# A change to a kernel

A Trainium2 kernel in raw Bass. Each change is traced through the code before it is run; then its result is given, and at the end why.

## The inputs

The reference program's inputs, by name, type and shape:

~~~text
r_dense_x: float32 [2048, 128]
ids: int32 [2048, 26]
tbl_0: float32 [12500, 128]
tbl_1: float32 [1250, 128]
tbl_2: float32 [12500, 128]
tbl_3: float32 [125000, 128]
tbl_4: float32 [12500, 128]
tbl_5: float32 [12500, 128]
tbl_6: float32 [1000, 128]
tbl_7: float32 [12500, 128]
tbl_8: float32 [1000, 128]
tbl_9: float32 [1250, 128]
tbl_10: float32 [12500, 128]
tbl_11: float32 [1000, 128]
tbl_12: float32 [1000, 128]
tbl_13: float32 [1000, 128]
tbl_14: float32 [1000, 128]
tbl_15: float32 [1250, 128]
tbl_16: float32 [1250, 128]
tbl_17: float32 [1250, 128]
tbl_18: float32 [1250, 128]
tbl_19: float32 [1250, 128]
tbl_20: float32 [1250, 128]
tbl_21: float32 [1000, 128]
tbl_22: float32 [1000, 128]
tbl_23: float32 [1250, 128]
tbl_24: float32 [1000, 128]
tbl_25: float32 [1000, 128]
W_top1: float32 [479, 512]
b_top1: float32 [512]
W_top2: float32 [512, 256]
b_top2: float32 [256]
W_top3: float32 [256, 1]
~~~

## The kernel

This version passes the check below.

~~~python
from contextlib import ExitStack
import numpy as np
import concourse.bass as bass
from concourse import mybir
from concourse.alu_op_type import AluOpType as ALU
ACT = mybir.ActivationFunctionType
F32 = mybir.dt.float32
F32R = mybir.dt.float32r
I32 = mybir.dt.int32
P = 128
B = 2048
D = 128
F = 26
TILES = B // P
CT = 2
CHUNKS = TILES // CT
CS = CT * P
Q = 32
QUADS = P // Q
ONE_HOT = [6, 8, 11, 12, 13, 14, 21, 22, 24, 25]
GATHERED = [f for f in range(F) if f not in ONE_HOT]
NO, NG = len(ONE_HOT), len(GATHERED)
ROWS = 1000
KT = 8
assert ROWS <= KT * P
DENSE = 26
ORDER = GATHERED + [DENSE] + ONE_HOT
NF = F + 1
GROUP = 4
GROUPS = [list(range(g, min(g + GROUP, NG))) for g in range(0, NG, GROUP)]
NGR = len(GROUPS)
GS = NF - 1
ROW_BUFS = 3
PK = (NF - 1) // 2
PAIRS = PK * NF
ZT = [(s, min(P, PAIRS - s)) for s in range(0, PAIRS, P)]
NZ = len(ZT)
FULL = sum(n == P for _, n in ZT)
H1, H2 = 512, 256
T1, T2 = H1 // P, H2 // P
MLP_USES = T1 + T2 + 1
RING = 16
UNITS = NO * KT
HALF = NO // 2
assert PAIRS == NF * (NF - 1) // 2 and KT % 2 == 0
LP = NO // 2
LB = 3
PU = 2 * KT
assert NO % 2 == 0 and RING == PU
PARTS = 2
LEAD = (0, 4, 12, 20, 32)
LAST = (CHUNKS - 1) * MLP_USES
def build(nc, t_, out):
    ctx = ExitStack()
    with ctx:
        def sb(name, shape, dt=F32):
            return ctx.enter_context(nc.sbuf_tensor(name, shape, dt))
        def pb(name, shape):
            return ctx.enter_context(nc.psum_tensor(name, shape, F32))
        def sem(name):
            return ctx.enter_context(nc.semaphore(name))
        gather_ids = sb("gather_ids", [P, TILES, NG], I32)
        rows = [sb(f"rows{b}", [P, NG, D]) for b in range(ROW_BUFS)]
        xt = sb("xt", [P, CS, NF])
        dense_x = sb("dense_x", [P, CS])
        ids = [sb(f"ids{h}", [P, HALF, CS], I32) for h in range(2)]
        ids_from = sb("ids_from", [P, NO, CS])
        onehot = sb("onehot", [P, RING, CS], F32R)
        table = sb("table", [P, NO, 2, KT, D], F32R)
        first_i = sb("first_i", [P, 1], I32)
        first = sb("first", [P, 1])
        ident = sb("ident", [P, P])
        lower = sb("lower", [P, PK, PK])
        zs = sb("zs", [P, GS, Q])
        packed = [sb(f"packed{t}", [P, PK, NF]) for t in range(CT)]
        zt = sb("zt", [P, NZ + 1, CS])
        h1 = sb("h1", [P, T1, CS])
        h2 = sb("h2", [P, T2, CS])
        w1 = sb("w1", [P, NZ + 1, H1])
        w2 = sb("w2", [P, T1, H2])
        cols = sb("cols", [P, T1 + T2 + T2])
        y = sb("y", [P, TILES])
        raw = [b[:, a:a + n, :].rearrange("p a s -> p (a s)").rearrange("p (k d) -> p k d", k=KT)
               for b, a, n in ((h1, 0, T1), (zt, 0, NZ + 1), (w1, 0, 2), (w1, 2, 2), (w2, 0, T1))]
        RAWS = len(raw)
        ps_lk = [pb(f"ps_lk{i}", [P, 2, CS]) for i in range(LB)]
        ps_tr = pb("ps_tr", [P, 512])
        ps_gram = pb("ps_gram", [P, Q, Q])
        ps_mlp = pb("ps_mlp", [P, 512])
        ps_zt = pb("ps_zt", [P, 512])
        s_gids = sem("s_gids")
        s_ids = [sem(f"s_ids{h}") for h in range(2)]
        s_from = sem("s_from")
        s_densex = sem("s_densex")
        s_densez = sem("s_densez")
        s_rows = [[sem(f"s_rows{b}_{g}") for g in range(NGR)] for b in range(ROW_BUFS)]
        s_raw = [sem(f"s_raw{j}") for j in range(NO)]
        s_w = sem("s_w")
        s_cols = sem("s_cols")
        s_out = sem("s_out")
        s_ident = sem("s_ident")
        s_const = sem("s_const")
        s_first = sem("s_first")
        s_high = sem("s_high")
        s_low = sem("s_low")
        s_unit = sem("s_unit")
        s_unit_used = sem("s_unit_used")
        s_tr = sem("s_tr")
        s_lk = sem("s_lk")
        s_turned = sem("s_turned")
        s_xdense = sem("s_xdense")
        s_go = sem("s_go")
        s_gpart = sem("s_gpart")
        s_zero = sem("s_zero")
        s_zs = sem("s_zs")
        s_pack1 = sem("s_pack1")
        s_packed = sem("s_packed")
        s_ztps = sem("s_ztps")
        s_zt = sem("s_zt")
        s_mlp = sem("s_mlp")
        s_act = sem("s_act")
        s_carrier = {e: sem(f"s_carrier_{e}") for e in ("dve", "pool", "sp")}
        def bank(c, i):
            return ps_lk[(c * LP + i) % LB]
        def mlp_bank(n):
            return (ps_mlp, ps_zt)[n % 2]
        def last1_bank(t, j):
            return ps_lk[j][:, 0, 0:P] if j < LB else (ps_tr, ps_mlp)[t][:, 0:P]
        def last2_bank(t, j):
            return ((ps_tr, ps_zt)[j][:, 0:P], ps_lk[j][:, 0, 0:P])[t]
        def last3_bank():
            return ps_lk[2][:, 0, :]
        block = ctx.enter_context(nc.Block())
        @block.sync
        def _(sp):
            def load_ids(c, h):
                if c > 0:
                    sp.wait_ge(s_from, (c - 1) * 2 + h + 1)
                    sp.sem_inc(s_carrier["sp"], 1)
                sp.dma_start(ids[h][:, :, :].rearrange("p a s -> p (a s)"),
                             t_["ids_onehot"][c * 2 + h:c * 2 + h + 1, :].to_broadcast([P, HALF * CS])
                             ).then_inc(s_ids[h], 16)
            def load_dense_x(c):
                if c > 0:
                    sp.wait_ge(s_xdense, c)
                    sp.sem_inc(s_carrier["sp"], 1)
                sp.dma_start(dense_x[:, :], t_["dense"][:, c * CS:(c + 1) * CS]).then_inc(s_densex, 16)
            def load_dense_z(c):
                if c > 0:
                    sp.wait_ge(s_mlp, (c - 1) * MLP_USES + T1)
                    sp.sem_inc(s_carrier["sp"], 1)
                sp.dma_start(zt[:, NZ, :], t_["dense"][:, c * CS:(c + 1) * CS]).then_inc(s_densez, 16)
            def load_raw(j):
                if j >= RAWS:
                    sp.wait_ge(s_low, j - RAWS + 1)
                sp.dma_start(raw[j % RAWS][:, :, :], t_[f"tbl_{ONE_HOT[j]}"].rearrange("(p k) d -> p k d", k=KT)
                             ).then_inc(s_raw[j], 16)
            sp.dma_start(gather_ids[:, :, :], t_["ids_gather"].rearrange("p (t f) -> p t f", t=TILES)).then_inc(s_gids, 16)
            load_ids(0, 0)
            for j in range(3):
                load_raw(j)
            load_ids(0, 1)
            for j in range(3, NO):
                load_raw(j)
            load_dense_x(0)
            for h in range(2):
                load_ids(1, h)
            sp.dma_start(cols[:, :], t_["cols"]).then_inc(s_cols, 16)
            sp.wait_ge(s_low, NO)
            load_dense_z(0)
            sp.dma_start(w1[:, 0:FULL, :], t_["w1"][0:FULL * P, :].rearrange("(k p) n -> p k n", p=P)).then_inc(s_w, 16)
            sp.dma_start(w1[0:ZT[-1][1], FULL, :], t_["w1"][FULL * P:PAIRS, :]).then_inc(s_w, 16)
            sp.dma_start(w1[:, NZ, :], t_["w1"][PAIRS:PAIRS + D, :]).then_inc(s_w, 16)
            sp.dma_start(w2[:, :, :], t_["W_top2"].rearrange("(k p) n -> p k n", p=P)).then_inc(s_w, 16)
            load_dense_x(1)
            for c in range(1, CHUNKS):
                if c + 1 < CHUNKS:
                    for h in range(2):
                        load_ids(c + 1, h)
                    load_dense_x(c + 1)
                load_dense_z(c)
            sp.wait_ge(s_act, LAST + CT * (T1 + T2) + 1)
            sp.dma_start(out.rearrange("(p t) o -> p (t o)", t=TILES), y[:, :]).then_inc(s_out, 16)
            sp.wait_ge(s_out, 16)
        @block.gpsimd
        def _(pool):
            def gather(n, g):
                for r in GROUPS[g]:
                    pool.indirect_dma_start(
                        rows[n % ROW_BUFS][:, r, :], None, t_[f"tbl_{GATHERED[r]}"],
                        bass.IndirectOffsetOnAxis(ap=gather_ids[:, n, r:r + 1], axis=0)
                    ).then_inc(s_rows[n % ROW_BUFS][g], 16)
            pool.iota(first_i[:, :], pattern=[[0, 1]], base=0, channel_multiplier=-KT).then_inc(s_const, 1)
            pool.memset(ident[:, :], 0.0).then_inc(s_ident, 1)
            pool.memset(lower[:, :, :], 1.0).then_inc(s_const, 1)
            pool.wait_ge(s_ident, 1)
            pool.affine_select(out=ident[:, :], in_=ident[:, :], compare_op=ALU.not_equal, fill=1.0,
                               base=0, pattern=[[-1, P]], channel_multiplier=1).then_inc(s_ident, 1)
            pool.wait_ge(s_const, 2)
            pool.affine_select(out=lower[:, :, :], in_=lower[:, :, :], compare_op=ALU.is_gt, fill=0.0,
                               base=1, pattern=[[1, PK], [-1, PK]], channel_multiplier=0).then_inc(s_const, 1)
            pool.wait_ge(s_gids, 16)
            for n in range(TILES):
                for h in range(2):
                    b = n * PARTS + h
                    if 0 < b < len(LEAD):
                        pool.wait_ge(s_unit_used, LEAD[b])
                    elif b >= len(LEAD):
                        pool.wait_ge(s_go, max(b - 2 * PARTS, 0) + 1)
                    gather(n, 2 * h)
                    gather(n, 2 * h + 1)
        @block.vector
        def _(dve):
            def make_units(c, lo, hi):
                for u in range(lo, hi):
                    j, k = divmod(u, KT)
                    if u % (HALF * KT) == 0:
                        dve.wait_ge(s_from, c * 2 + (j // HALF + 1))
                    if u % 2 == 0 and c * UNITS + u >= RING:
                        dve.wait_ge(s_unit_used, (c * UNITS + u - RING) // 2 + 1)
                    nc.vector.tensor_scalar(onehot[:, u % RING, :], ids_from[:, j, :],
                                            float(k), None, ALU.is_equal).then_inc(s_unit, 1)
            def pack(c, t):
                dve.wait_ge(s_gpart, (c * CT + t + 1) * PARTS)
                if c * CT + t > 0:
                    dve.wait_ge(s_packed, c * CT + t)
                    dve.sem_inc(s_carrier["dve"], 1)
                nc.vector.transpose(zs[:, :, :], ps_gram[:, :, 0:GS].rearrange("p s g -> p g s")).then_inc(s_zs, 1)
                dve.wait_ge(s_zs, c * CT + t + 1)
                if c > 0:
                    dve.wait_ge(s_ztps, (c - 1) * CT + t + 1)
                nc.vector.tensor_copy(packed[t][:, :, :], zs[:, GS - 1:GS - 1 - PK:-1, NF - 1::-1][:, :, 0:NF]
                                      ).then_inc(s_pack1, 1)
                dve.wait_ge(s_pack1, c * CT + t + 1)
                dve.sem_inc(s_carrier["dve"], 1)
                nc.vector.copy_predicated(packed[t][:, :, 0:PK], lower[:, :, :].bitcast(I32), zs[:, 0:PK, 0:PK]
                                          ).then_inc(s_packed, 1)
            nc.vector.memset(ps_gram[:, :, :], 0.0).then_inc(s_zero, 1)
            dve.wait_ge(s_const, 1)
            nc.vector.tensor_copy(first[:, :], first_i[:, :]).then_inc(s_first, 1)
            for j in range(NO):
                dve.wait_ge(s_high, j + 1)
                nc.vector.tensor_tensor(table[:, j, 1, :, :], raw[j % RAWS][:, :, :],
                                        table[:, j, 0, :, :].bitcast(F32), ALU.subtract).then_inc(s_low, 1)
                make_units(0, j * KT, (j + 1) * KT)
            dve.wait_ge(s_const, 3)
            make_units(1, 0, 2 * PU)
            pack(0, 0)
            make_units(1, 2 * PU, 4 * PU)
            pack(0, 1)
            for c in range(1, CHUNKS - 1):
                make_units(c, 4 * PU, UNITS)
                make_units(c + 1, 0, 2 * PU)
                pack(c, 0)
                make_units(c + 1, 2 * PU, 4 * PU)
                pack(c, 1)
            make_units(CHUNKS - 1, 4 * PU, UNITS)
            for t in range(CT):
                pack(CHUNKS - 1, t)
        @block.scalar
        def _(act):
            def high(j):
                act.wait_ge(s_raw[j], 16)
                nc.scalar.copy(table[:, j, 0, :, :], raw[j % RAWS][:, :, :]).then_inc(s_high, 1)
            def shift_ids(c, h):
                act.wait_ge(s_ids[h], (c + 1) * 16)
                if c > 0:
                    act.wait_ge(s_unit, (c - 1) * UNITS + (h + 1) * (HALF * KT))
                nc.scalar.activation(ids_from[:, h * HALF:(h + 1) * HALF, :], ids[h][:, :, :], ACT.Identity,
                                     bias=first[:, :]).then_inc(s_from, 1)
            def evac_pair(c, i):
                act.wait_ge(s_unit_used, (c * UNITS + (i + 1) * PU) // 2)
                nc.scalar.copy(xt[:, :, NG + 1 + 2 * i:NG + 3 + 2 * i].rearrange("p s f -> p f s"), bank(c, i)[:, :, :]
                               ).then_inc(s_lk, 1)
            def evac_dense(c):
                act.wait_ge(s_densex, (c + 1) * 16)
                nc.scalar.copy(xt[:, :, NG], dense_x[:, :]).then_inc(s_xdense, 1)
            def evac_group(c, t, g):
                act.wait_ge(s_tr, (c * CT + t) * NGR + g + 1)
                n, a = len(GROUPS[g]), GROUPS[g][0]
                nc.scalar.copy(xt[:, t * P:(t + 1) * P, a:a + n].rearrange("p s f -> p f s"),
                               ps_tr[:, 0:n * P].rearrange("p (f s) -> p f s", f=n)).then_inc(s_turned, 1)
            def evac_zt(c, t):
                act.wait_ge(s_ztps, c * CT + t + 1)
                nc.scalar.copy(zt[:, 0:FULL, t * P:(t + 1) * P],
                               ps_zt[:, 0:FULL * P].rearrange("p (k s) -> p k s", k=FULL))
                nc.scalar.copy(zt[0:ZT[-1][1], FULL, t * P:(t + 1) * P],
                               ps_zt[0:ZT[-1][1], FULL * P:(FULL + 1) * P]).then_inc(s_zt, 1)
            def relu1(m, j):
                act.wait_ge(s_mlp, m * MLP_USES + j + 1)
                nc.scalar.activation(h1[:, j, :], mlp_bank(j)[:, 0:CS], ACT.Relu, bias=cols[:, j:j + 1]
                                     ).then_inc(s_act, 1)
            def relu2(m, j):
                act.wait_ge(s_mlp, m * MLP_USES + T1 + j + 1)
                nc.scalar.activation(h2[:, j, :], mlp_bank(T1 + j)[:, 0:CS], ACT.Relu,
                                     bias=cols[:, T1 + j:T1 + j + 1]).then_inc(s_act, 1)
            def keep_y(m):
                act.wait_ge(s_mlp, m * MLP_USES + MLP_USES)
                nc.scalar.copy(y[:, m * CT:(m + 1) * CT], mlp_bank(T1 + T2)[:, 0:CT]).then_inc(s_act, 1)
            def last_relu1(t, j):
                act.wait_ge(s_mlp, LAST + t * T1 + j + 1)
                nc.scalar.activation(h1[:, j, t * P:(t + 1) * P], last1_bank(t, j), ACT.Relu, bias=cols[:, j:j + 1]
                                     ).then_inc(s_act, 1)
            def last_relu2(t, j):
                act.wait_ge(s_mlp, LAST + CT * T1 + t * T2 + j + 1)
                nc.scalar.activation(h2[:, j, t * P:(t + 1) * P], last2_bank(t, j), ACT.Relu,
                                     bias=cols[:, T1 + j:T1 + j + 1]).then_inc(s_act, 1)
            act.wait_ge(s_first, 1)
            shift_ids(0, 0)
            for j in range(3):
                high(j)
            shift_ids(0, 1)
            high(3)
            high(4)
            for i in range(LP):
                evac_pair(0, i)
                evac_group(0, i // NGR, i % NGR)
                if i < LP - 2:
                    high(5 + 2 * i)
                    if 6 + 2 * i < NO:
                        high(6 + 2 * i)
                elif i == LP - 2:
                    shift_ids(1, 0)
                    evac_dense(0)
            evac_group(0, 1, 1)
            shift_ids(1, 1)
            evac_group(0, 1, 2)
            evac_group(0, 1, 3)
            act.wait_ge(s_cols, 16)
            for c in range(1, CHUNKS):
                act.wait_ge(s_gpart, c * CT * PARTS)
                evac_pair(c, 0)
                evac_zt(c - 1, 0)
                evac_group(c, 0, 0 if c == 1 else 3)
                evac_pair(c, 1)
                if c > 1:
                    keep_y(c - 2)
                evac_dense(c)
                evac_zt(c - 1, 1)
                evac_pair(c, 2)
                if c == 1:
                    evac_group(c, 0, 1)
                if c + 1 < CHUNKS:
                    shift_ids(c + 1, 0)
                evac_pair(c, 3)
                evac_pair(c, 4)
                if c == 1:
                    evac_group(c, 0, 2)
                relu1(c - 1, 0)
                if c == 1:
                    evac_group(c, 0, 3)
                evac_group(c, 1, 0)
                relu1(c - 1, 1)
                evac_group(c, 1, 1)
                if c + 1 < CHUNKS:
                    shift_ids(c + 1, 1)
                relu1(c - 1, 2)
                evac_group(c, 1, 2)
                relu1(c - 1, 3)
                evac_group(c, 1, 3)
                relu2(c - 1, 0)
                if c + 1 < CHUNKS:
                    evac_group(c + 1, 0, 0)
                    evac_group(c + 1, 0, 1)
                relu2(c - 1, 1)
                if c + 1 < CHUNKS:
                    evac_group(c + 1, 0, 2)
            c = CHUNKS - 1
            evac_zt(c, 0)
            keep_y(c - 1)
            last_relu1(0, 0)
            last_relu1(0, 1)
            evac_zt(c, 1)
            last_relu1(0, 2)
            last_relu1(0, 3)
            for j in range(T1):
                last_relu1(1, j)
            for t in range(CT):
                for j in range(T2):
                    last_relu2(t, j)
            act.wait_ge(s_mlp, LAST + CT * (T1 + T2) + 1)
            nc.scalar.copy(y[:, c * CT:TILES], last3_bank()[:, 0:CT]).then_inc(s_act, 1)
        @block.tensor
        def _(pe):
            def lookup(c, i):
                if c * LP + i >= LB:
                    pe.wait_ge(s_lk, c * LP + i - LB + 1)
                for j in (2 * i, 2 * i + 1):
                    if c == 0:
                        pe.wait_ge(s_low, j + 1)
                    for k in range(KT):
                        u = j * KT + k
                        if c == 0 and k % 2 == 0:
                            pe.wait_ge(s_unit, u + 2)
                        elif k == 0:
                            pe.wait_ge(s_unit, c * UNITS + u + KT)
                        for part in range(2):
                            m = nc.tensor.matmul(bank(c, i)[:, j % 2, :], table[:, j, part, k, :],
                                                 onehot[:, u % RING, :],
                                                 start=(k == 0 and part == 0), stop=(k == KT - 1 and part == 1))
                        if k % 2 == 1:
                            m.then_inc(s_unit_used, 1)
            def turn(c, t, g):
                n = c * CT + t
                if n * NGR + g > 0:
                    pe.wait_ge(s_turned, n * NGR + g)
                pe.wait_ge(s_rows[n % ROW_BUFS][g], (n // ROW_BUFS + 1) * (16 * len(GROUPS[g])))
                for k, r in enumerate(GROUPS[g]):
                    i = nc.tensor.transpose(ps_tr[:, k * P:(k + 1) * P], rows[n % ROW_BUFS][:, r, :], ident[:, :])
                i.then_inc(s_tr, 1)
            def gram(c, t, part):
                if part == 0:
                    pe.wait_ge(s_lk, (c + 1) * LP)
                    pe.wait_ge(s_turned, (c * CT + t + 1) * NGR)
                    pe.wait_ge(s_xdense, c + 1)
                    if c * CT + t > 0:
                        pe.wait_ge(s_zs, c * CT + t)
                    else:
                        pe.wait_ge(s_zero, 1)
                for s in range(part * (Q // PARTS), (part + 1) * (Q // PARTS)):
                    for q in range(QUADS):
                        x = t * P + q * Q + s
                        i = nc.tensor.matmul(ps_gram[q * Q:q * Q + GS, s, 0:GS], xt[:, x, 0:GS],
                                             xt[:, x, 1:NF], start=True, stop=True)
                        if s == part * (Q // PARTS) + 4 and q == QUADS - 1:
                            i.then_inc(s_go, 1)
                i.then_inc(s_gpart, 1)
            def turn_pairs(c, t):
                pe.wait_ge(s_packed, c * CT + t + 1)
                if t > 0:
                    pe.wait_ge(s_zt, c * CT + t)
                elif c > 0:
                    pe.wait_ge(s_act, (c - 1) * MLP_USES + T1 + T2)
                flat = packed[t][:, :, :].rearrange("p k i -> p (k i)")
                for k, (a, n) in enumerate(ZT):
                    i = nc.tensor.transpose(ps_zt[0:n, k * P:(k + 1) * P], flat[:, a:a + n], ident[:, :])
                i.then_inc(s_ztps, 1)
            def layer1(m, j):
                if j == 0:
                    pe.wait_ge(s_zt, m * CT + CT)
                    pe.wait_ge(s_densez, m * 16 + 16)
                if j >= 2:
                    pe.wait_ge(s_act, m * MLP_USES + j - 1)
                elif j == 0 and m > 0:
                    pe.wait_ge(s_act, m * MLP_USES)
                for k in range(NZ + 1):
                    r = ZT[k][1] if k < NZ else D
                    i = nc.tensor.matmul(mlp_bank(j)[:, 0:CS], w1[0:r, k, j * P:(j + 1) * P], zt[0:r, k, :],
                                         start=(k == 0), stop=(k == NZ))
                i.then_inc(s_mlp, 1)
            def layer2(m, j):
                pe.wait_ge(s_act, m * MLP_USES + T1)
                for k in range(T1):
                    i = nc.tensor.matmul(mlp_bank(T1 + j)[:, 0:CS], w2[:, k, j * P:(j + 1) * P], h1[:, k, :],
                                         start=(k == 0), stop=(k == T1 - 1))
                i.then_inc(s_mlp, 1)
            def layer3(m):
                pe.wait_ge(s_act, m * MLP_USES + T1 + T2)
                for t in range(CT):
                    for k in range(T2):
                        i = nc.tensor.matmul(mlp_bank(T1 + T2)[:, t:t + 1], h2[:, k, t * P:(t + 1) * P],
                                             cols[:, T1 + T2 + k:T1 + T2 + k + 1], start=(k == 0), stop=(k == T2 - 1))
                i.then_inc(s_mlp, 1)
            def last1(t, j):
                if j == 0:
                    pe.wait_ge(s_zt, (CHUNKS - 1) * CT + t + 1)
                    pe.wait_ge(s_densez, CHUNKS * 16)
                if t > 0:
                    pe.wait_ge(s_act, LAST + min(j, LB - 1) + 1)
                for k in range(NZ + 1):
                    r = ZT[k][1] if k < NZ else D
                    i = nc.tensor.matmul(last1_bank(t, j), w1[0:r, k, j * P:(j + 1) * P], zt[0:r, k, t * P:(t + 1) * P],
                                         start=(k == 0), stop=(k == NZ))
                i.then_inc(s_mlp, 1)
            def last2(t, j):
                pe.wait_ge(s_act, LAST + (t + 1) * T1)
                for k in range(T1):
                    i = nc.tensor.matmul(last2_bank(t, j), w2[:, k, j * P:(j + 1) * P], h1[:, k, t * P:(t + 1) * P],
                                         start=(k == 0), stop=(k == T1 - 1))
                i.then_inc(s_mlp, 1)
            def last3():
                for t in range(CT):
                    pe.wait_ge(s_act, LAST + CT * T1 + (t + 1) * T2)
                    for k in range(T2):
                        i = nc.tensor.matmul(last3_bank()[:, t:t + 1], h2[:, k, t * P:(t + 1) * P],
                                             cols[:, T1 + T2 + k:T1 + T2 + k + 1], start=(k == 0), stop=(k == T2 - 1))
                i.then_inc(s_mlp, 1)
            pe.wait_ge(s_ident, 2)
            for i in range(LP):
                lookup(0, i)
                turn(0, i // NGR, i % NGR)
            gram(0, 0, 0)
            lookup(1, 0)
            gram(0, 0, 1)
            turn(0, 1, 1)
            lookup(1, 1)
            turn(0, 1, 2)
            lookup(1, 2)
            turn(0, 1, 3)
            gram(0, 1, 0)
            gram(0, 1, 1)
            for c in range(1, CHUNKS):
                turn_pairs(c - 1, 0)
                if c == 1:
                    turn(c, 0, 0)
                else:
                    turn(c, 0, 3)
                    layer3(c - 2)
                lookup(c, 3)
                turn_pairs(c - 1, 1)
                if c == 1:
                    turn(c, 0, 1)
                lookup(c, 4)
                if c == 1:
                    turn(c, 0, 2)
                    pe.wait_ge(s_cols, 16)
                    pe.wait_ge(s_w, 16 * 4)
                layer1(c - 1, 0)
                if c == 1:
                    turn(c, 0, 3)
                gram(c, 0, 0)
                if c + 1 < CHUNKS:
                    lookup(c + 1, 0)
                turn(c, 1, 0)
                layer1(c - 1, 1)
                turn(c, 1, 1)
                layer1(c - 1, 2)
                gram(c, 0, 1)
                turn(c, 1, 2)
                layer1(c - 1, 3)
                turn(c, 1, 3)
                if c + 1 < CHUNKS:
                    lookup(c + 1, 1)
                layer2(c - 1, 0)
                gram(c, 1, 0)
                if c + 1 < CHUNKS:
                    turn(c + 1, 0, 0)
                    lookup(c + 1, 2)
                    turn(c + 1, 0, 1)
                layer2(c - 1, 1)
                if c + 1 < CHUNKS:
                    turn(c + 1, 0, 2)
                gram(c, 1, 1)
            c = CHUNKS - 1
            turn_pairs(c, 0)
            layer3(c - 1)
            last1(0, 0)
            last1(0, 1)
            turn_pairs(c, 1)
            last1(0, 2)
            last1(0, 3)
            for j in range(T1):
                last1(1, j)
            for t in range(CT):
                for j in range(T2):
                    last2(t, j)
            last3()
def pair_row(a, b):
    f, g = min(a, b), max(a, b)
    return f * NF - f * (f + 1) // 2 + (g - f - 1)
def kernel(**inputs):
    import concourse.bacc as bacc
    from concourse.bass_utils import run_bass_kernel_spmd
    nc = bacc.Bacc("TRN2", target_bir_lowering=False, num_devices=1)
    x = {name: np.ascontiguousarray(a) for name, a in inputs.items()}
    slots = [(i, k) if i < k else (NF - 1 - i, NF - k) for k in range(1, PK + 1) for i in range(NF)]
    perm = [pair_row(ORDER[f], ORDER[g]) for f, g in slots] + list(range(PAIRS, PAIRS + D))
    arrays = {name: x[name] for name in ["W_top2"] + [f"tbl_{f}" for f in GATHERED]}
    for f in ONE_HOT:
        arrays[f"tbl_{f}"] = np.concatenate([x[f"tbl_{f}"], np.zeros((KT * P - ROWS, D), np.float32)])
    arrays["w1"] = x["W_top1"][perm]
    arrays["cols"] = np.ascontiguousarray(np.concatenate(
        [x["b_top1"].reshape(T1, P), x["b_top2"].reshape(T2, P), x["W_top3"].reshape(T2, P)]).T)
    ids = x["ids"].reshape(P, TILES, F)
    arrays["dense"] = np.ascontiguousarray(x["r_dense_x"].reshape(P, TILES, D).transpose(2, 1, 0)).reshape(D, B)
    arrays["ids_gather"] = np.ascontiguousarray(ids[:, :, GATHERED]).reshape(P, TILES * NG)
    arrays["ids_onehot"] = np.ascontiguousarray(
        ids[:, :, ONE_HOT].reshape(P, CHUNKS, CT, NO).transpose(1, 3, 2, 0)).reshape(CHUNKS * 2, HALF * CS)
    t_ = {n: nc.dram_tensor(f"in_{n}", a.shape, mybir.dt.from_np(a.dtype), kind="ExternalInput").ap()
          for n, a in arrays.items()}
    out = nc.dram_tensor("out_y", (B, 1), F32, kind="ExternalOutput").ap()
    build(nc, t_, out)
    r = run_bass_kernel_spmd(nc, [{f"in_{n}": a for n, a in arrays.items()}], core_ids=[0])
    return r.results[0]["out_y"]
~~~

## The check

Each version is built for the chip and then run in the instruction-level simulator with its race detector on. The run must end, and the outputs must be finite and agree with the reference within bounds. A version can fail by a data race, a semaphore race, a deadlock, NaN or inf, wrong values, a read of memory that it has not written, or a refusal by the build. The simulator fills memory that was never written with NaN and refuses most reads of bytes that still belong to an earlier tile.

## Change 1, to the kernel above

~~~diff
--- before.py
+++ after.py
@@ -64,11 +64,10 @@
         xt = sb("xt", [P, CS, NF])
         dense_x = sb("dense_x", [P, CS])
         ids = [sb(f"ids{h}", [P, HALF, CS], I32) for h in range(2)]
-        ids_from = sb("ids_from", [P, NO, CS])
         onehot = sb("onehot", [P, RING, CS], F32R)
         table = sb("table", [P, NO, 2, KT, D], F32R)
-        first_i = sb("first_i", [P, 1], I32)
-        first = sb("first", [P, 1])
+        own_i = sb("own_i", [P, KT], I32)
+        own = sb("own", [P, KT])
         ident = sb("ident", [P, P])
         lower = sb("lower", [P, PK, PK])
         zs = sb("zs", [P, GS, Q])
@@ -90,7 +89,6 @@
         ps_zt = pb("ps_zt", [P, 512])
         s_gids = sem("s_gids")
         s_ids = [sem(f"s_ids{h}") for h in range(2)]
-        s_from = sem("s_from")
         s_densex = sem("s_densex")
         s_densez = sem("s_densez")
         s_rows = [[sem(f"s_rows{b}_{g}") for g in range(NGR)] for b in range(ROW_BUFS)]
@@ -100,7 +98,7 @@
         s_out = sem("s_out")
         s_ident = sem("s_ident")
         s_const = sem("s_const")
-        s_first = sem("s_first")
+        s_own = sem("s_own")
         s_high = sem("s_high")
         s_low = sem("s_low")
         s_unit = sem("s_unit")
@@ -135,7 +133,7 @@
         def _(sp):
             def load_ids(c, h):
                 if c > 0:
-                    sp.wait_ge(s_from, (c - 1) * 2 + h + 1)
+                    sp.wait_ge(s_unit, (c - 1) * UNITS + (h + 1) * (HALF * KT))
                     sp.sem_inc(s_carrier["sp"], 1)
                 sp.dma_start(ids[h][:, :, :].rearrange("p a s -> p (a s)"),
                              t_["ids_onehot"][c * 2 + h:c * 2 + h + 1, :].to_broadcast([P, HALF * CS])
@@ -190,7 +188,7 @@
                         rows[n % ROW_BUFS][:, r, :], None, t_[f"tbl_{GATHERED[r]}"],
                         bass.IndirectOffsetOnAxis(ap=gather_ids[:, n, r:r + 1], axis=0)
                     ).then_inc(s_rows[n % ROW_BUFS][g], 16)
-            pool.iota(first_i[:, :], pattern=[[0, 1]], base=0, channel_multiplier=-KT).then_inc(s_const, 1)
+            pool.iota(own_i[:, :], pattern=[[1, KT]], base=0, channel_multiplier=KT).then_inc(s_const, 1)
             pool.memset(ident[:, :], 0.0).then_inc(s_ident, 1)
             pool.memset(lower[:, :, :], 1.0).then_inc(s_const, 1)
             pool.wait_ge(s_ident, 1)
@@ -215,11 +213,11 @@
                 for u in range(lo, hi):
                     j, k = divmod(u, KT)
                     if u % (HALF * KT) == 0:
-                        dve.wait_ge(s_from, c * 2 + (j // HALF + 1))
+                        dve.wait_ge(s_ids[j // HALF], (c + 1) * 16)
                     if u % 2 == 0 and c * UNITS + u >= RING:
                         dve.wait_ge(s_unit_used, (c * UNITS + u - RING) // 2 + 1)
-                    nc.vector.tensor_scalar(onehot[:, u % RING, :], ids_from[:, j, :],
-                                            float(k), None, ALU.is_equal).then_inc(s_unit, 1)
+                    nc.vector.tensor_scalar(onehot[:, u % RING, :], ids[j // HALF][:, j % HALF, :],
+                                            own[:, k:k + 1], None, ALU.is_equal).then_inc(s_unit, 1)
             def pack(c, t):
                 dve.wait_ge(s_gpart, (c * CT + t + 1) * PARTS)
                 if c * CT + t > 0:
@@ -237,7 +235,7 @@
                                           ).then_inc(s_packed, 1)
             nc.vector.memset(ps_gram[:, :, :], 0.0).then_inc(s_zero, 1)
             dve.wait_ge(s_const, 1)
-            nc.vector.tensor_copy(first[:, :], first_i[:, :]).then_inc(s_first, 1)
+            nc.vector.tensor_copy(own[:, :], own_i[:, :]).then_inc(s_own, 1)
             for j in range(NO):
                 dve.wait_ge(s_high, j + 1)
                 nc.vector.tensor_tensor(table[:, j, 1, :, :], raw[j % RAWS][:, :, :],
@@ -262,12 +260,6 @@
             def high(j):
                 act.wait_ge(s_raw[j], 16)
                 nc.scalar.copy(table[:, j, 0, :, :], raw[j % RAWS][:, :, :]).then_inc(s_high, 1)
-            def shift_ids(c, h):
-                act.wait_ge(s_ids[h], (c + 1) * 16)
-                if c > 0:
-                    act.wait_ge(s_unit, (c - 1) * UNITS + (h + 1) * (HALF * KT))
-                nc.scalar.activation(ids_from[:, h * HALF:(h + 1) * HALF, :], ids[h][:, :, :], ACT.Identity,
-                                     bias=first[:, :]).then_inc(s_from, 1)
             def evac_pair(c, i):
                 act.wait_ge(s_unit_used, (c * UNITS + (i + 1) * PU) // 2)
                 nc.scalar.copy(xt[:, :, NG + 1 + 2 * i:NG + 3 + 2 * i].rearrange("p s f -> p f s"), bank(c, i)[:, :, :]
@@ -305,11 +297,8 @@
                 act.wait_ge(s_mlp, LAST + CT * T1 + t * T2 + j + 1)
                 nc.scalar.activation(h2[:, j, t * P:(t + 1) * P], last2_bank(t, j), ACT.Relu,
                                      bias=cols[:, T1 + j:T1 + j + 1]).then_inc(s_act, 1)
-            act.wait_ge(s_first, 1)
-            shift_ids(0, 0)
             for j in range(3):
                 high(j)
-            shift_ids(0, 1)
             high(3)
             high(4)
             for i in range(LP):
@@ -320,10 +309,8 @@
                     if 6 + 2 * i < NO:
                         high(6 + 2 * i)
                 elif i == LP - 2:
-                    shift_ids(1, 0)
                     evac_dense(0)
             evac_group(0, 1, 1)
-            shift_ids(1, 1)
             evac_group(0, 1, 2)
             evac_group(0, 1, 3)
             act.wait_ge(s_cols, 16)
@@ -340,8 +327,6 @@
                 evac_pair(c, 2)
                 if c == 1:
                     evac_group(c, 0, 1)
-                if c + 1 < CHUNKS:
-                    shift_ids(c + 1, 0)
                 evac_pair(c, 3)
                 evac_pair(c, 4)
                 if c == 1:
@@ -352,8 +337,6 @@
                 evac_group(c, 1, 0)
                 relu1(c - 1, 1)
                 evac_group(c, 1, 1)
-                if c + 1 < CHUNKS:
-                    shift_ids(c + 1, 1)
                 relu1(c - 1, 2)
                 evac_group(c, 1, 2)
                 relu1(c - 1, 3)
~~~

### Trace

1. Hunks in order.
 - Allocations: `ids_from`, `first_i`, `first` go; `own_i` [128, 8] I32 and `own` [128, 8] fp32 come.
 - Semaphores: `s_from` and `s_first` go; `s_own` comes.
 - `load_ids` for c > 0: waits on `s_unit` instead of `s_from`.
 - Pool `iota`: fills `own_i` with pattern `[[1, KT]]` and `channel_multiplier=KT`.
 - `make_units`: waits on `s_ids[j // HALF]`; reads `ids[j // HALF][:, j % HALF, :]` and the pointer scalar `own[:, k:k + 1]`.
 - DVE preamble: `tensor_copy(own, own_i)` increments `s_own`.
 - ACT: `shift_ids`, all its calls, and `act.wait_ge(s_first, 1)` go.

2. Are the values the same? The old test was ids − 8p == k. The new one is ids == own[p, k], and the iota gives own[p, k] = 8p + k. The table is laid out by `"(p k) d -> p k d"`, so row 8p + k sits at partition p, slot k. At p = 127, k = 7 the value is 1023, far below 2^24, so the fp32 conversion is exact. The arithmetic agrees.

3. Are the operands legal? `ids` is an int32 SBUF stream that the Vector engine converts, and `own[:, k:k + 1]` is a [128, 1] fp32 pointer scalar. Both start at partition 0. For j = 9, `ids[1][:, 4, :]` is the last of HALF = 5 slots. For u = 79, k is 7, the last column of `own`. Nothing leaves its bounds. SBUF use shrinks, since `ids_from` was 10 KiB per partition.

4. Does the ids data arrive before its reads? At u = 0 the line `dve.wait_ge(s_ids[0], (c + 1) * 16)` asks for 16 in c = 0 and 32 in c = 1; u = 40 does the same for half 1. One DMA adds 16 per chunk and half, so the full count means that the data landed.

5. Can a reload overwrite ids still being read? `load_ids(1, 0)` waits for `s_unit` ≥ 40, that is, units 0 to 39 finished. `load_ids(1, 1)` waits for 80. In a middle trip, `load_ids(2, 0)` waits for 80 + 40 = 120; for chunk 7, `load_ids(7, 1)` waits for 6·80 + 80 = 560. Each value is the last reader of that half. Because the DVE has already waited for the previous 16 before those units, two increments of one `s_ids[h]` are never in flight together. The WAR and the semaphore use are both closed by the `s_unit` wait.

6. Does SP now stall into a cycle? At the start, `load_ids(1, 1)` waits for `s_unit` ≥ 80 ahead of `cols`, `load_dense_z(0)` and the weights.
 - Unit 78 needs `s_unit_used` ≥ (78 − 16)/2 + 1 = 32, which is `lookup(0, 3)`. That depends on the raw loads, the gathers and ACT evacuations, all of which need only DMAs issued earlier by SP or Pool.
 - `dense_x(0)` is issued before the stall, so `evac_dense(0)` can run. ACT reaches `s_cols` only after chunk 0's groups, and PE needs `s_cols` and `s_w` only before `layer1(0, 0)`.
 - In c = 1, `load_ids(2, 1)` waits for 160, reached by `make_units(1, 64, 80)`. These units need `lookup(1, 3)`, which sits before `layer1(0, 0)` on PE and needs nothing later from SP.
 - `load_dense_z(c)` waits for `layer1(c - 1, 3)` before `load_ids(c + 2, …)`, but those ids are needed only in the next DVE trip. No cycle forms, and the last trip issues no further ids.

7. What leaves with the ACT waits? The removed ones are `s_first`, `s_ids` and `s_unit`. The remaining ACT work waits for its own sources: `high` on `s_raw`, `evac_pair` on `s_unit_used`, `evac_group` on `s_tr`, with the `s_gpart` wait still guarding `xt` at each chunk. None of it leaned on `shift_ids`.

8. Who writes `own` before the first read, and what orders the two? The writer is `nc.vector.tensor_copy(own[:, :], own_i[:, :]).then_inc(s_own, 1)`. Searching for `s_own` finds only its allocation and this increment; no engine waits on it. The old `first` was written by the DVE and read by ACT behind `act.wait_ge(s_first, 1)`; that edge disappeared and nothing took its place.

9. Does some other wait on the DVE stand in? Between the copy and unit 0 come `dve.wait_ge(s_high, 1)`, the `tensor_tensor` into `table[:, 0, 1]`, and `dve.wait_ge(s_ids[0], 16)`.
 - `s_high` comes from ACT's `high(0)`, which waits only on `s_raw[0]`, a DMA with no predecessor on the DVE.
 - `s_ids[0]` comes from SP's first load, which also follows nothing.
 - For u = 0 to 15 the condition `u >= RING` is false, so there is no `s_unit_used` wait. `s_high` ≥ 2 before j = 1 likewise comes from a raw load only.
 The first edge that loops back through the DVE is at u = 16: `s_unit_used` ≥ 1, from PE after `s_unit` ≥ 2. So 16 reads of `own`, starting with column 0 at unit 0, have no semaphore edge from the write.

10. Is program order on one engine enough? The Trainium skill, on VectorE, says that the DRAIN does not make a same-engine read-after-write safe, and that a [P, 1] operand used by the next op can be read stale. It also reports that one intervening DVE op removed the effect on silicon, and the `tensor_tensor` is one here. That is an observed timing result rather than an ordering edge in the program. This code itself fences same-engine dependences on the DVE: `pack` waits on `s_zs`, `s_pack1` and even `s_packed` before rewriting `zs`. Under a check that wants an order for each pair of accesses, the `own` pair remains unordered.

11. Weighing. Values, bounds, ids reuse and progress hold up. The unordered write and read of `own` is present on every schedule and is met at the first `tensor_scalar`. The race would be reported at the access. The forecast is a data race on `own`; the remaining doubt is whether the intervening `tensor_tensor` is taken as sufficient order.

Verdict before the run: it fails with a data race (chance of passing: 15 in 100).

### Result

The version failed with a data race.

~~~text
RaceCondition: Single-core race (core 0)
READ(own) without proper synchronization with prior op WRITE(own) which is DVE instruction #2, but this READ is only synchronized with DVE instructions through #0.
Prior Instruction I-980 : DVE TensorCopy wait:S[s_const]>=1 out=[dt.float32@own_set:[[8, 128], [1, 8]]] in=[dt.int32@own_i_set:[[8, 128], [1, 8]]]  update:S[s_own]++1
Current Instruction I-984 : DVE TensorScalarPtr wait:S[s_ids0]>=16 out=[dt.float32r@onehot_set:[[4096, 128], [1, 256]]] in=[dt.int32@ids0_set:[[1280, 128], [1, 256]], dt.float32@own_set:[[8, 128], [1, 1]]] op0=AluOpType.is_equal reverse0=False op1=AluOpType.bypass reverse1=False apply_transpose=False is_tensor_scalar_addr=False is_scalar_tensor_tensor=False is_tensor_tensor_scan=False negate_second_output=False  update:S[s_unit]++1
~~~

## Trying a fix

Step 8, with steps 9 and 10, found this. WRITE(own), DVE instruction #2, is the `tensor_copy` I-980 that raises `s_own`; READ(own), I-984, is unit 0's `tensor_scalar`, waiting only for `s_ids0` ≥ 16 and ordered through #0. The DVE must wait for `s_own` before any unit.

~~~diff
--- before.py
+++ after.py
@@ -237,4 +237,5 @@
             dve.wait_ge(s_const, 1)
             nc.vector.tensor_copy(own[:, :], own_i[:, :]).then_inc(s_own, 1)
+            dve.wait_ge(s_own, 1)
             for j in range(NO):
                 dve.wait_ge(s_high, j + 1)
~~~

`own` is written once, so one wait after the copy orders all later units. The copy is its only incrementer and needs only the `iota`, so the wait for 1 cannot block. No memory or semaphore is added. The remaining risk is a hidden fault in the `ids` reloads, but their `s_unit` waits cover the last readers and SP's earlier stall closes no cycle. A pass is expected. Chance of passing: 93 in 100.

The patched version passed the check.

The run confirms that the single wait on `s_own` closes the race and that no second fault shows in the simulator; the patched version was not run on a chip. It cures the fault. It gives up the allowance for the first `tensor_tensor` to start before the copy completes. A wait in `make_units` at c = 0, u = 0, ahead of the `tensor_scalar`, would order the same reads and keep that allowance.

## Why change 1 failed

The deciding rule, from the message, is that program order on the Vector engine does not count as synchronization. In the kernel before the change, `first` was read by ACT behind `act.wait_ge(s_first, 1)`. The change moved the reader onto the Vector engine and dropped the wait.

On a chip, the `tensor_tensor` stands between write and read, and the Trainium skill's VectorE page measured that one intervening op removes such stale reads in the cases tried. Harm is therefore unlikely (not run), though the page does not offer that as a guarantee.

The trace in hindsight. The forecast was right, and by the real cause. Steps 8 and 9 decided it, and their conclusions hold. One detail of step 9 is wrong: the DMA behind `s_ids[0]` is not SP's first load but its second, issued after the one into `gather_ids`. It still waits for nothing on the DVE. The recount agrees: `s_unit_used` is first awaited at u = 16, so units 0 to 15 lack the edge; the reload waits are 40, 80, 120, 160 and 560; unit 78 needs 32 in chunk 0 and 72 in chunk 1. The doubt left in step 11, whether the intervening `tensor_tensor` satisfies the check, is settled by the message: it does not. The pass of the patched version also supports steps 5 and 6 in the simulator, since the patch leaves the reload waits and their order as they were.

To carry over. When a change moves a reader onto the engine that writes its operand, check that a wait or an explicit drain ahead of the read still shows the write complete, a wait on the write's own semaphore or through a chain that follows it; the checker accepts neither program order nor an intervening Vector instruction that nothing waits for as that edge.
